# A change to a kernel

A Trainium2 kernel in raw Bass. Each change is traced through the code before it is run; then its result is given, and at the end why.

## The inputs

The reference program's inputs, by name, type and shape:

~~~text
x: float32 [1250, 1024]
src: int32 [20000]
dst: int32 [20000]
edge_type_8: int32 [20000]
L0_gnn_weight: float32 [8, 1024, 1024]
L0_gnn_root: float32 [1024, 1024]
L0_gnn_bias: float32 [1024]
L0_gnn_w_gate: float32 [2048, 1024]
L0_gnn_b_gate: float32 [1024]
L1_gnn_W: float32 [1024, 1024]
L1_gnn_b: float32 [1024]
~~~

## The kernel

This version passes the check below. Parts that the changes do not touch are left out, as marked.

~~~python
import concourse.bass as bass
from concourse import mybir
from contextlib import ExitStack
F32 = mybir.dt.float32
F32R = mybir.dt.float32r
# ... lines 6 to 12 stand in the diff
P = 128
N, D, R, E = 1250, 1024, 8, 20000
NT = (N + P - 1) // P
NPAD = NT * P
LAST = N - (NT - 1) * P
KT = D // P
# ... lines 19 to 26 stand in the diff
EPS = 1e-5
UNITS_Y = 2 * R
TILES_BODY = 2 * NT
# ... lines 30 to 42 stand in the diff
PLACE_TILE = 19
PLACE_TILES = 5
CHUNK = 16
CHUNKS = ECOL // CHUNK
SORT_TILES = PLACE_TILE + PLACE_TILES * CHUNKS
# ... lines 48 to 69 stand in the diff
    def link(self, ins):
        ins.then_inc(self.sem, 1)
        self.at = self.at + 1
        self.eng.wait_ge(self.sem, self.at)
def gnn_resnorm_kernel(nc, x, src, dst, edge_type, w_rel, w_root, b_root, w_gate, b_gate, w_gcn, b_gcn, out):
    def dram(name, shape, dt=F32):
        return nc.dram_tensor(name, shape, dt, kind="Internal").ap()
# ... lines 77 to 83 stand in the diff
    edge_d = dram("edge_rows", (2, E), F16)
    ctx = ExitStack()
    with ctx:
        KB = 1024
        base = (nc.sbuf_base + 63) // 64 * 64
# ... lines 89 to 94 left out
        def place(name, shape, dt, where, skip=0):
            return nc.alloc_sbuf_tensor_at(name, shape, dt, offset=at[where] + skip)
        def small(name, shape, dt):
            nonlocal base
            t = nc.alloc_sbuf_tensor_at(name, shape, dt, offset=base)
            size = mybir.dt.size(dt)
            for s in shape[1:]:
                size *= s
            base += (size + 31) // 32 * 32
            return t
# ... lines 105 to 108 left out
        WORK = place("WORK", [P, 7 * D], F32, "work")
        SPHI = place("SPHI", [P, 2 * D], F32R, "split_hi")
        SPLO = place("SPLO", [P, 2 * D], F32R, "split_lo")
        STAGE = place("STAGE", [P, 2, HW], F32, "stage")
        ONEHOT = place("ONEHOT", [P, SLOTS, P], F32R, "onehot")
# ... lines 114 to 125 left out
        BIAS_GCN = place("BIAS_GCN", [P, D], F32, "xt_hi", 4 * NPAD * 4)
# ... lines 127 to 132 left out
        sp_hi = SPHI[:, :].rearrange("p (r n) -> p r n", r=SLOTS)
# ... lines 134 to 142 stand in the diff
        XIN = WORK[:, 5 * D:7 * D].rearrange("p (r n) -> p r n", r=2)
        ROOT = WORK[:, 6 * D:7 * D]
# ... lines 145 to 160 left out
        DSTHOT = place("DSTHOT", [P, HOTS, NCOL], BF16, "split_hi")
        SRCHOT = place("SRCHOT", [P, HOTS, P], BF16, "raw_w", KB)
        TALLY = place("TALLY", [P, 2, NCOL], I32, "split_hi", HOTS * NCOL * 2)
        WORTH = place("WORTH", [P, ETILES], F32, "raw_w")
# ... lines 165 to 174 left out
        def field(name, shape, dt):
            nonlocal fields_at
            t = place(name, shape, dt, "work", fields_at)
            size = mybir.dt.size(dt)
            for s in shape[1:]:
                size *= s
            fields_at += (size + 31) // 32 * 32
            return t
# ... lines 183 to 188 left out
        CARRY = field("CARRY", [P, CHUNKS, NT], F32)
# ... lines 190 to 201 left out
        FIRST = field("FIRST", [EPART, CHUNK], F32)
        SHARE = field("SHARE", [EPART, CHUNK], F32)
# ... lines 204 to 210 stand in the diff
        RREC = place("RREC", [P, 2, RING, 4], I32, "records", 16 * ETILES)
        IOTA = small("IOTA", [P, P], F16)
# ... lines 213 to 220 stand in the diff
        COLS = place("COLS", [P, NCOL], F16, "early", 8 * ETILES + 4 * ECOL)
        T10 = place("T10", [P, 4, NT], F32, "onehot", 768)
        T10I = place("T10I", [P, NT], I32, "onehot", 928)
        DEG = place("DEG", [P, NT], F32, "onehot", 1792)
        DEG_MAX = small("DEG_MAX", [P, 1], F32)
        LARGE = small("LARGE", [1, 1], I32)
        STATS = small("STATS", [P, 2, 6], F32)
        MV = small("MV", [P, 2], F32)
        VAR = small("VAR", [P, 1], F32)
# ... lines 230 to 236 stand in the diff
            return ctx.enter_context(nc.semaphore(name))
# ... lines 238 to 254 left out
        rows_total = sem("rows_total")
        offsets = sem("offsets")
        pos_ready = sem("pos_ready")
# ... lines 258 to 269 left out
        hot_ready = sem("hot_ready")
        src_fields = sem("src_fields")
        src_hot_ready = sem("src_hot_ready")
        cells_done = sem("cells_done")
# ... lines 274 to 276 left out
        cells_taken = sem("cells_taken")
        cells_added = sem("cells_added")
# ... lines 279 to 292 stand in the diff
        u0_turned = sem("u0_turned")
# ... lines 294 to 345 left out
        def u_parts(t):
            cols = slice(HW, D) if t == 1 else slice(0, HW)
# ... lines 348 to 374 left out
        def after(eng, s, value):
            if not (isinstance(value, int) and value <= 0):
                eng.wait_ge(s, value)
        @block.sync
        def _(sp):
# ... lines 380 to 417 left out
            def load_root(t):
                sp.dma_start(ROOT.rearrange("p (h n) -> p h n", h=2), root_d[bass.ds(t * P, P), :, :]).then_inc(u_in, 16)
            def load_u(t):
                after(sp, u_ready, t)
                sp.dma_start(SUMS, agg_d[bass.ds(t * P, P), :]).then_inc(u_in, 16)
# ... lines 423 to 429 stand in the diff
                if t == 2:
# ... lines 431 to 434 left out
                for rows, part in ((GATE[t % 2].rearrange("p (h n) -> p h n", h=2), gate_d), (gate_upper_of(t), upper_d)):
                    sp.dma_start(rows, part[bass.ds(t * P, P), :, :]).then_inc(gate_in[t % 2], 16)
# ... lines 437 to 457 left out
                load_gate_slice(1, t)
# ... lines 459 to 467 stand in the diff
            load_gate(0)
# ... lines 469 to 479 left out
            def load_c(d, b):
                after(sp, c_split, d - 1)
                sp.dma_start(CIN[b][:, :], count_d[:, bass.ds(d * NPAD, NPAD)]).then_inc(c_in[b], 16)
# ... lines 483 to 505 left out
        def _(pool):
# ... lines 507 to 509 left out
            nc.gpsimd.affine_select(out=IDENT[:, :], in_=IDENT[:, :], compare_op=ALU.not_equal, fill=1.0, base=0,
                                    pattern=[[-1, P]], channel_multiplier=1).then_inc(consts, 1)
            nc.gpsimd.iota(IOTA[:, :], pattern=[[1, P]], base=0, channel_multiplier=0,
                           allow_small_or_imprecise_dtypes=True).then_inc(consts, 1)
            nc.gpsimd.iota(LANE[:, :], pattern=[[0, 1]], base=0, channel_multiplier=1,
                           allow_small_or_imprecise_dtypes=True).then_inc(consts, 1)
# ... lines 516 to 522 stand in the diff
            nc.gpsimd.memset(PADREC[:, :, 2:3].bitcast(F32), -1.0).then_inc(pad_set, 1)
# ... lines 524 to 548 left out
            for i in range(turns):
                pool.wait_ge(pos_ready, i + 1)
# ... lines 551 to 556 left out
            pool.dma_start(REC[:, :, :].rearrange("p t f -> p (t f)"),
                           rec_d.rearrange("(p t) f -> p (t f)", p=P)).then_inc(sorted_in, 16)
# ... lines 559 to 594 stand in the diff
# ... lines 595 to 624 left out
        def _(pe):
# ... lines 626 to 637 left out
            def gemm(i, jt, b, first_unit=False):
# ... lines 639 to 647 left out
                for k in range(4 * b, 4 * b + 4):
                    if first_unit and t == 0:
                        pe.wait_ge(w_split, k + 1)
                    for n, (lhs, rhs) in enumerate(((xhi, whi), (xhi, wlo), (xlo, whi))):
                        last = pe.matmul(PG[:, bank, :], lhs[:, k, t * P:(t + 1) * P], rhs[:, j % 2, k, :],
# ... lines 653 to 675 stand in the diff
# ... lines 676 to 714 left out
            def turn_u0(t):
# ... lines 716 to 719 left out
                slot = row_slot(rows_hi, t)
# ... lines 721 to 738 left out
            def half_tile(s):
# ... lines 740 to 744 left out
                t, h = divmod(s - STEPS_GEMM, 2)
# ... lines 746 to 757 stand in the diff
# ... lines 758 to 761 left out
            for q in range(2, SORT_TILES):
                for b in range(2):
                    gemm(q // TILES_BODY, q % TILES_BODY, b, first_unit=q < NT)
# ... lines 765 to 776 stand in the diff
                for k in range(KT // 2):
                    last = pe.transpose(PM[:, 0, k * P:(k + 1) * P], USUM[:, HW + k * P:HW + (k + 1) * P], IDENT[:, :])
# ... lines 779 to 908 left out
        def _(act):
# ... lines 910 to 916 left out
            def w_high(k, high, raw):
                nc.scalar.activation(high[:, k, :], raw[:, k, :], ACT.Copy).then_inc(w_hi, 1)
            def evac(i, jt):
# ... lines 920 to 923 left out
                nc.scalar.activation(STAGE[:, b, :], PG[:, jt % 4, :], ACT.Copy).then_inc(evac_done, 1)
            def store_y(i, jt):
# ... lines 926 to 928 left out
                act.dma_start(y_d[bass.ds(q * P, P), :], STAGE[:, b, :]).then_inc(y_out[b], 16)
            def w_high_next(i, jt):
                j, k = jt // NT, jt % NT - 1
                b = (j + 1) % 2
# ... lines 933 to 957 stand in the diff
            def take_upper(n):
                act.wait_ge(upper_done, n + 1)
                act.wait_ge(y_out[n % 2], 16 * ((UNITS_Y + 4) * NT // 2 + n // 2))
                nc.scalar.activation(STAGE[:, n % 2, :], PG[:, upper_bank(n), :], ACT.Copy).then_inc(upper_taken, 1)
            def store_upper(n):
                row = ((UNITS_Y + 4 + n % 2) * NT + n // 2) * P
                act.wait_ge(upper_taken, n + 1)
                act.dma_start(y_d[row:row + P, :], STAGE[:, n % 2, :]).then_inc(y_out[n % 2], 16)
            def tile_end(s):
# ... lines 967 to 971 left out
# ... lines 972 to 990 stand in the diff
# ... lines 991 to 993 left out
            for jt in range(TILES_BODY - 1):
                evac(0, jt)
                store_y(0, jt)
# ... lines 997 to 1006 stand in the diff
# ... lines 1007 to 1009 left out
                    nc.scalar.activation(gcn_hi[:, k, cols], gcn_raw_of(h, slice(k, k + 1))[:, 0, :], ACT.Copy).then_inc(gcn_high_done, 1)
            def u_high(t):
# ... lines 1012 to 1014 left out
                nc.scalar.activation(u_parts(t)[0], PM[:, 0, :], ACT.Copy).then_inc(u_hi, 1)
# ... lines 1016 to 1091 left out
        def _(dve):
# ... lines 1093 to 1135 left out
            def key_hots(c, b):
                cols = slice(c * CHUNK, (c + 1) * CHUNK)
# ... lines 1138 to 1141 left out
            def hot_chunk(c):
# ... lines 1143 to 1146 left out
                cols = slice(c * CHUNK, (c + 1) * CHUNK)
# ... lines 1148 to 1150 left out
            def take_histogram(c):
# ... lines 1152 to 1154 left out
                V.tensor_copy(BEFORE[0][:, c, :, :], PM[:, 2, 0:CHUNK * NT].rearrange("p (e g) -> p e g", e=CHUNK)).then_inc(hist_taken, 1)
            def degrees():
                take_histogram(CHUNKS - 1)
# ... lines 1158 to 1166 stand in the diff
                link(V.tensor_tensor(COUNT_16[:, 0, :], COUNT_I[:, 0, :], COUNT_I[:, 1, :], ALU.subtract))
# ... lines 1168 to 1175 left out
            def group_starts():
# ... lines 1177 to 1179 left out
                link(V.tensor_copy(T10[:, 1, :], T10I[:, :]))
                link(V.memset(T10[:, 2, 0:1], 0.0))
# ... lines 1182 to 1196 stand in the diff
                                     CARRY[:, c, :].unsqueeze(1).to_broadcast([P, CHUNK - 1, NT]), ALU.add))
                link(V.tensor_scalar(START_LOW[:, :, :], START_I[:, :, :], SPLIT - 1, None, ALU.bitwise_and))
# ... lines 1199 to 1203 left out
                V.tensor_scalar(LANEHOT[:, :, 0:EPART], EDGE_ROWS[:, 0, :].rearrange("p (e q) -> p e q", e=CHUNK), LANE[:, 0:1], None,
                                ALU.is_equal).then_inc(lanes_ready, 1)
            def ranks_a(c):
                cols = slice(c * CHUNK, (c + 1) * CHUNK)
# ... lines 1208 to 1224 left out
            def positions(c):
# ... lines 1226 to 1236 stand in the diff
                elif q == 1:
# ... lines 1238 to 1255 left out
                elif q >= PLACE_TILE:
                    c, part = divmod(q - PLACE_TILE, PLACE_TILES)
# ... lines 1258 to 1264 stand in the diff
                        ranks_b(c)
                    elif part == 3:
                        shares(c)
                    else:
# ... lines 1269 to 1276 stand in the diff
                V.tensor_reduce(DEG_MAX[:, :], DEG[:, :], AXIS_X, ALU.max).then_inc(deg_max_ready, 1)
# ... lines 1278 to 1283 left out
                V.tensor_scalar(t_half, t_dst, 1, None, ALU.arith_shift_right)
# ... lines 1285 to 1348 stand in the diff
                V.tensor_tensor(rows, rows, row_slot(rows_lo, t), ALU.add).then_inc(u0_summed, 1)
            def u0_low(t):
                dve.wait_ge(u0_hi, t + 1)
                V.tensor_tensor(turned_slot(xlo, t), PG[:, 0, :].rearrange("p (k n) -> p k n", n=P),
                                turned_slot(xhi, t).bitcast(F32), ALU.subtract).then_inc(u0_split, 1)
            def upper_gate_work(s):
                t, odd = divmod(s - (STEPS_GEMM - 7), 2)
                if 0 <= t < NT and not odd:
                    u0_sum(t)
# ... lines 1358 to 1374 stand in the diff
                    x_low(1)
# ... lines 1376 to 1381 left out
            def start_sums(run):
                dve.wait_ge(bias_in, run * 16 + 16)
                V.tensor_copy(U[:, 1:NT, :], U[:, 0:1, :].to_broadcast([P, NT - 1, HW])).then_inc(work_clear, 1)
                dve.wait_ge(work_clear, run + 1)
# ... lines 1386 to 1393 stand in the diff
            for row in raw[:4]:
                last = V.memset(row, 0.0)
            last.then_inc(rows_free, 1)
# ... lines 1397 to 1411 stand in the diff
                if t == 0:
# ... lines 1413 to 1416 left out
                V.tensor_tensor(USUM[:, HW:D], U[:, t, :], ROOT[:, HW:D], ALU.add).then_inc(u_ready, 1)
            def gcn_low(k):
# ... lines 1419 to 1421 left out
                V.tensor_tensor(gcn_lo[:, k, 0:HW], gcn_raw_of(0, slice(k, k + 1))[:, 0, :], gcn_hi[:, k, 0:HW].bitcast(F32),
                                ALU.subtract).then_inc(gcn_split[0], 1)
# ... lines 1424 to 1534 left out
            def counts_high(d, b):
# ... lines 1536 to 1540 left out
                V.tensor_copy(counts_of(d, b)[0], CIN[b][:, :]).then_inc(c_high, 1)
            def counts_low(d, b):
                dve.wait_ge(c_high, d + 1)
                high, low = counts_of(d, b)
                V.tensor_tensor(low, CIN[b][:, :], high.bitcast(F32), ALU.subtract).then_inc(c_split, 1)
# ... lines 1546 to 1548 left out
            def finish(d, b):
# ... lines 1550 to 1552 left out
                    return
# ... lines 1554 to 1560 stand in the diff
                dve.wait_ge(res_in[b], (d - b) * 8 + 16)
                link(V.scalar_tensor_tensor(y, y, 0.0, res[b], ALU.max, ALU.add))
                norm(y, out_ready, d + NT)
            def finish_halves(d, b):
                y = result[b]
                after(dve, out_done[b], (d - b) * 8)
                dve.wait_ge(res_in[b], (d - b) * 8 + 16)
# ... lines 1568 to 1574 stand in the diff
                link(last)
# ... lines 1576 to 1612 left out
~~~

## The check

Each version is built for the chip and then run in the instruction-level simulator with its race detector on. The run must end, and the outputs must be finite and agree with the reference within bounds. A version can fail by a data race, a semaphore race, a deadlock, NaN or inf, wrong values, a read of memory that it has not written, or a refusal by the build. The simulator fills memory that was never written with NaN and refuses most reads of bytes that still belong to an earlier tile.

## Change 1, to the kernel above

~~~diff
--- before.py
+++ after.py
@@ -6,7 +6,7 @@
 F16 = mybir.dt.float16
 BF16 = mybir.dt.bfloat16
 I32 = mybir.dt.int32
-I16 = mybir.dt.int16
+U16 = mybir.dt.uint16
 ALU = mybir.AluOpType
 ACT = mybir.ActivationFunctionType
 AXIS_X = mybir.AxisListType.X
@@ -19,8 +19,9 @@
 HW = 512
 EPART, ECOL = 125, E // 125
 EROWS = ECOL // 2
-NPAIR = (E // 2 + N // 2 + NT * (P - 1)) // P
-ETILES = 2 * NPAIR
+PER = 3
+NTRI = ((E + (PER - 1) * N) // PER + NT * (P - 1)) // P
+ETILES = PER * NTRI
 NKEY = NT * R
 FAR = 1 << 20
 RING = 8
@@ -30,13 +31,14 @@
 SUBSTEPS = 2 * TILES_BODY
 YROWS = R * NPAD
 NCOL = NPAD // 2
-HIGH_CELL = 1 << 16
+HIGH_CELL = 1 << 15
+ROUND = float(1 << 23)
 SPLIT = 1024
 EXACT = 256
-AHEAD = 2
-HOTS = 8
+HOTS = 2 * PER
 EARLY = 5
 SLOTS = 4
+RAWS = 8
 EDGE_TILE = 3
 HIST_TILE = 4
 PREFIX_TILE = 16
@@ -48,22 +50,21 @@
 SETUP_STEP = 148
 COUNT_FROM, COUNT_TO = 150, 216
 RUN0_FROM, RUN0_TO = 229, 315
-RUN1_FROM, RUN1_TO = 324, 413
+RUN1_FROM, RUN1_TO = 325, 413
 TURN0_STEP = 417
 SUMS0_STEP, ROWS1_STEP = 219, 321
 LEAD = 2
 STEPS_GEMM = SUBSTEPS * (UNITS_Y + 4) // 2
 STEPS_ALL = STEPS_GEMM + 2 * NT
-def spread(start, end, count=NPAIR):
+def spread(start, end, count=NTRI):
     steps = end - start
     bounds = [k * count // steps for k in range(steps + 1)]
     return {start + k: range(bounds[k], bounds[k + 1]) for k in range(steps)}
-COUNT_GROUPS = NPAIR // 2
-COUNT_PAIRS = {s: range(2 * these.start, 2 * these.stop) for s, these in spread(COUNT_FROM, COUNT_TO, COUNT_GROUPS).items()}
-RUN0_PAIRS = spread(RUN0_FROM, RUN0_TO)
-RUN1_PAIRS = spread(RUN1_FROM, RUN1_TO)
-def ahead(pairs):
-    return {s - LEAD: these for s, these in pairs.items()}
+COUNT_TRIS = spread(COUNT_FROM, COUNT_TO)
+RUN0_TRIS = spread(RUN0_FROM, RUN0_TO)
+RUN1_TRIS = spread(RUN1_FROM, RUN1_TO)
+def ahead(tris):
+    return {s - LEAD: these for s, these in tris.items()}
 class Chain:
     def __init__(self, eng, sem):
         self.eng, self.sem, self.at = eng, sem, 0
@@ -77,7 +78,7 @@
     y_d = dram("y", ((UNITS_Y + 6) * NPAD, HW))
     agg_d = dram("agg", (NPAD, HW))
     x1_d = dram("x1", (NPAD, D))
-    count_d = dram("edge_count", (P, NT * NPAD), I16)
+    count_d = dram("edge_count", (P, NT * NPAD), U16)
     hhi_d = dram("h_hi", (KT * P, D))
     hlo_d = dram("h_lo", (KT * P, D))
     rec_d = dram("records", (P * ETILES, 4), I32)
@@ -134,9 +135,9 @@
         sp_lo = SPLO[:, :].rearrange("p (r n) -> p r n", r=SLOTS)
         HST_HI = place("HST_HI", [P, D], F32R, "stage")
         HST_LO = place("HST_LO", [P, D], F32R, "xt_hi", (UT + D) * 4)
-        CIN = [place("CIN0", [P, NPAD], I16, "raw_w"), place("CIN1", [P, NPAD], I16, "stage")]
+        CIN = [place("CIN0", [P, NPAD], U16, "raw_w"), place("CIN1", [P, NPAD], U16, "stage")]
         U = WORK[:, 0:NT * HW].rearrange("p (g n) -> p g n", g=NT)
-        COUNT = WORK[:, 0:NT * NPAD // 2].bitcast(I16).rearrange("p (g n) -> p g n", g=NT)
+        COUNT = WORK[:, 0:NT * NPAD // 2].bitcast(U16).rearrange("p (g n) -> p g n", g=NT)
         RAW2 = place("RAW2", [P, 2, HW], F32, "raw_w")
         RAW3 = place("RAW3", [P, 2, HW], F32, "early")
         raw = [WORK[:, 5 * D + r * HW:5 * D + (r + 1) * HW] for r in range(4)] + [RAW2[:, 0, :], RAW2[:, 1, :], RAW3[:, 0, :], RAW3[:, 1, :]]
@@ -204,7 +205,8 @@
         O_POS = field("O_POS", [EPART, CHUNK], I32)
         O_LANE = field("O_LANE", [EPART, CHUNK], I32)
         O_TILE = field("O_TILE", [EPART, CHUNK], I32)
-        O_HALF = field("O_HALF", [EPART, CHUNK], I32)
+        O_THIRD = field("O_THIRD", [EPART, CHUNK], F32)
+        O_ROW = field("O_ROW", [EPART, CHUNK], F32)
         assert fields_at <= at["raw_w"] - at["work"] + 4 * KB
         KEY = place("KEY", [EPART, ECOL], F32, "onehot")
         REC = place("REC", [P, ETILES, 4], I32, "records")
@@ -213,8 +215,11 @@
         IDX = small("IDX", [P, 2, RING], I32)
         LANE = small("LANE", [P, 1], F32)
         IDENT = small("IDENT", [P, P], F32)
-        GROUP = small("GROUP", [1, NPAIR], I32)
+        GROUP = small("GROUP", [1, NTRI], I32)
         DINV = small("DINV", [P, NT], F32)
+        DINV_OUT = small("DINV_OUT", [P, NT], F32)
+        LANE_I = small("LANE_I", [P, 1], I32)
+        CELL_WORTH = small("CELL_WORTH", [P, 2], F32)
         SRC_LOC = place("SRC_LOC", [P, ETILES], F32, "early")
         CELL = place("CELL", [P, ETILES], F32, "early", 4 * ETILES)
         ADDR = place("ADDR", [EPART, ECOL], I32, "early", 8 * ETILES)
@@ -230,7 +235,7 @@
         RSTD = small("RSTD", [P, 1], F32)
         MINUS_HALF = small("MINUS_HALF", [P, NT], F32)
         assert base <= nc.sbuf_usable_end, (base, nc.sbuf_usable_end)
-        PAIRSUM = place("PAIRSUM", [1, 2, NPAIR], F32, "onehot", 1024)
+        TRISUM = place("TRISUM", [1, 2, NTRI], F32, "onehot", 1024)
         PG = ctx.enter_context(nc.psum_tensor("PG", [P, 4, HW], F32))
         PM = ctx.enter_context(nc.psum_tensor("PM", [P, 4, HW], F32))
         def sem(name):
@@ -279,14 +284,14 @@
         count_out = sem("count_out")
         work_clear = sem("work_clear")
         rows_free = sem("rows_free")
-        got = [sem(f"got{b}") for b in range(2 * SLOTS)]
+        got = [sem(f"got{b}") for b in range(RAWS)]
         row_scaled = sem("row_scaled")
-        pair_summed = sem("pair_summed")
+        row_added = sem("row_added")
         msg_hi = sem("msg_hi")
         msg_split = sem("msg_split")
-        pair_ready = sem("pair_ready")
-        pair_done = sem("pair_done")
-        pair_added = sem("pair_added")
+        tri_ready = sem("tri_ready")
+        tri_done = sem("tri_done")
+        tri_added = sem("tri_added")
         agg_out = sem("agg_out")
         u0_in = [sem(f"u0_in{b}") for b in range(4)]
         u0_summed = sem("u0_summed")
@@ -423,7 +428,7 @@
                 load_root(t)
             def load_gate(t):
                 if t == 0:
-                    sp.wait_ge(pair_done, 2 * NPAIR)
+                    sp.wait_ge(tri_done, 2 * NTRI)
                 if t == 1:
                     sp.wait_ge(u_ready, 2)
                     sp.wait_ge(u0_turned, NT)
@@ -459,9 +464,9 @@
             for t in range(NT // 2, KT):
                 sp.wait_ge(upper_done, 2 * (t - 2))
                 load_gate_slice(1, t)
-            sp.wait_ge(msg_split, 2 * NPAIR - 2)
+            sp.wait_ge(msg_split, 2 * NTRI - 2)
             load_root(0)
-            sp.wait_ge(msg_split, 2 * NPAIR - 1)
+            sp.wait_ge(msg_split, 2 * NTRI - 1)
             sp.dma_start(USUM[:, 0:HW], agg_d[0:P, :]).then_inc(sums0_in, 16)
             sp.wait_ge(u0_summed, NT)
             sp.dma_start(BIAS_GATE[:, :], b_gate.partition_broadcast(P)).then_inc(bias_gate_in, 16)
@@ -516,7 +521,7 @@
             nc.gpsimd.iota(COLS[:, :], pattern=[[1, NCOL]], base=0, channel_multiplier=0,
                            allow_small_or_imprecise_dtypes=True).then_inc(consts, 1)
             nc.gpsimd.memset(MINUS_HALF[:, :], -0.5).then_inc(consts, 1)
-            nc.gpsimd.iota(PAIRSUM[:, 1, :], pattern=[[P, NPAIR]], base=0, channel_multiplier=0,
+            nc.gpsimd.iota(TRISUM[:, 1, :], pattern=[[P, NTRI]], base=0, channel_multiplier=0,
                            allow_small_or_imprecise_dtypes=True).then_inc(consts, 1)
             nc.gpsimd.memset(PADREC[:, :, 0:1], FAR).then_inc(pad_set, 1)
             nc.gpsimd.memset(PADREC[:, :, 1:2], 0).then_inc(pad_set, 1)
@@ -559,36 +564,42 @@
             pool.wait_ge(sorted_in, 16)
             pool.wait_ge(deg_ready, 1)
             nc.gpsimd.tensor_tensor(DINV[:, :], DEG[:, :], MINUS_HALF[:, :], ALU.pow).then_inc(dinv_ready, 1)
-            def src_hot(pair):
-                after(pool, cells_done, pair + AHEAD + 1 - HOTS // 2)
-                for e in range(2):
-                    tile = 2 * pair + e
+            def src_hot(tri):
+                after(pool, cells_done, tri - 1)
+                for e in range(PER):
+                    tile = PER * tri + e
                     last = nc.gpsimd.tensor_scalar(SRCHOT[:, tile % HOTS, :], IOTA[:, 0:P], SRC_LOC[:, tile:tile + 1], None,
                                                    ALU.is_equal)
                 last.then_inc(src_hot_ready, 1)
             pool.wait_ge(src_fields, 1)
-            for pair in range(NPAIR):
-                src_hot(pair)
-            pool.wait_ge(cells_added, NPAIR + AHEAD)
+            for tri in range(NTRI):
+                src_hot(tri)
+            pool.wait_ge(cells_added, NTRI)
             pool.dma_start(count_d, COUNT.rearrange("p g n -> p (g n)")).then_inc(count_out, 16)
             def bias_into_sums(run):
                 pool.dma_start(U[:, 0, :], b_root[run * HW:(run + 1) * HW].partition_broadcast(P)).then_inc(bias_in, 16)
             pool.wait_ge(count_out, 16)
             bias_into_sums(0)
+            def row_free(row):
+                tri, e = divmod(row, PER)
+                if e == PER - 1:
+                    after(pool, msg_split, tri + 1)
+                else:
+                    after(pool, row_added, (PER - 1) * tri + e + 1)
             for run in range(2):
                 for b in range(2):
                     pool.wait_ge(y_out[b], 16 * R * NT // 2 * (run + 1))
                 pool.wait_ge(rows_free, run + 1)
                 for tile in range(ETILES):
-                    pair = tile // 2 + run * NPAIR
-                    after(pool, msg_split if tile % 2 else pair_summed, pair - (SLOTS - 1))
+                    row_free(run * ETILES + tile - RAWS)
                     pool.sem_inc(passed_pool, 1)
+                    slot = (run * ETILES + tile) % RAWS
                     pool.indirect_dma_start(
-                        out=raw[tile % (2 * SLOTS)], out_offset=None, in_=y_d[0:(run + 1) * YROWS, :],
+                        out=raw[slot], out_offset=None, in_=y_d[0:(run + 1) * YROWS, :],
                         in_offset=bass.IndirectOffsetOnAxis(ap=REC[:, tile, 0:1], axis=0),
-                        bounds_check=(run + 1) * YROWS - 1, oob_is_err=False).then_inc(got[tile % (2 * SLOTS)], 16)
+                        bounds_check=(run + 1) * YROWS - 1, oob_is_err=False).then_inc(got[slot], 16)
                 if run == 0:
-                    pool.wait_ge(pair_added, NPAIR)
+                    pool.wait_ge(tri_added, NTRI)
                     pool.dma_start(agg_d[0:NPAD, :].rearrange("(g p) n -> p g n", p=P), U).then_inc(agg_out, 16)
                     pool.wait_ge(agg_out, 16)
                     bias_into_sums(1)
@@ -653,23 +664,24 @@
                                          start=(k == 0 and n == 0), stop=(k == KT - 1 and n == 2))
                 if b == 1:
                     last.then_inc(gemm_done, 1)
-            def count_pair(pair, n):
-                pe.wait_ge(hot_ready, pair + 1)
-                pe.wait_ge(src_hot_ready, pair + 1)
-                pe.wait_ge(cells_taken, pair + (AHEAD - 1))
-                for e in range(2):
+            def count_tri(tri):
+                pe.wait_ge(hot_ready, tri + 1)
+                pe.wait_ge(src_hot_ready, tri + 1)
+                after(pe, cells_taken, tri - 1)
+                for e in range(PER):
+                    slot = (PER * tri + e) % HOTS
                     for h in range(2):
-                        last = pe.matmul(PM[:, 2 * (n % 2) + h, 0:NCOL // 2], SRCHOT[:, (2 * n + e) % HOTS, :],
-                                         DSTHOT[:, (2 * n + e) % HOTS, h * (NCOL // 2):(h + 1) * (NCOL // 2)],
-                                         start=(e == 0), stop=(e == 1))
+                        last = pe.matmul(PM[:, 2 * (tri % 2) + h, 0:NCOL // 2], SRCHOT[:, slot, :],
+                                         DSTHOT[:, slot, h * (NCOL // 2):(h + 1) * (NCOL // 2)],
+                                         start=(e == 0), stop=(e == PER - 1))
                 last.then_inc(cells_done, 1)
-            def message_pair(pair, slot, run):
-                pair = pair + run * NPAIR
-                pe.wait_ge(pair_ready, pair + 1)
-                pe.wait_ge(msg_split, pair + 1)
-                after(pe, pair_added, pair + 1 - SLOTS)
+            def message_tri(tri, run):
+                slot, tri = tri % SLOTS, tri + run * NTRI
+                pe.wait_ge(tri_ready, tri + 1)
+                pe.wait_ge(msg_split, tri + 1)
+                after(pe, tri_added, tri + 1 - SLOTS)
                 pe.matmul(PM[:, slot, :], ONEHOT[:, slot, :], sp_hi[:, slot, :], start=True, stop=False)
-                pe.matmul(PM[:, slot, :], ONEHOT[:, slot, :], sp_lo[:, slot, :], start=False, stop=True).then_inc(pair_done, 1)
+                pe.matmul(PM[:, slot, :], ONEHOT[:, slot, :], sp_lo[:, slot, :], start=False, stop=True).then_inc(tri_done, 1)
             def turn_edges():
                 pe.wait_ge(edge_cast, 1)
                 pe.wait_ge(x_split, 2 * 4)
@@ -746,12 +758,11 @@
                 if h == 0 and t + 1 < NT:
                     turn_u0(t + 1)
                 gate_upper(t, h)
-            def steps(start, end, pairs={}, pair_step=None):
+            def steps(start, end, tris={}, tri_step=None):
                 for s in range(start, end):
                     half_tile(s)
-                    for pair in pairs.get(s, ()):
-                        pair_step(pair, pair)
-            pe.sem_inc(cells_done, AHEAD)
+                    for tri in tris.get(s, ()):
+                        tri_step(tri)
             turn_x(0)
             turn_x(1)
             for b in range(2):
@@ -765,12 +776,12 @@
                 if q + 2 < NT:
                     turn_x(q + 2)
                 sort_matmuls(q)
-            steps(2 * SORT_TILES, RUN0_FROM, COUNT_PAIRS, count_pair)
+            steps(2 * SORT_TILES, RUN0_FROM, COUNT_TRIS, count_tri)
             pe.wait_ge(deg_max_ready, 1)
-            pe.wait_ge(cells_taken, NPAIR + AHEAD)
+            pe.wait_ge(cells_taken, NTRI)
             pe.transpose(PM[:, 3, 0:P], DEG_MAX[:, 0:1].to_broadcast([P, P]), IDENT[:, :]).then_inc(deg_max_turned, 1)
-            steps(RUN0_FROM, RUN1_FROM, RUN0_PAIRS, lambda pair, n: message_pair(pair, n % SLOTS, 0))
-            steps(RUN1_FROM, TURN0_STEP, RUN1_PAIRS, lambda pair, n: message_pair(pair, n % SLOTS, 1))
+            steps(RUN0_FROM, RUN1_FROM, RUN0_TRIS, lambda tri: message_tri(tri, 0))
+            steps(RUN1_FROM, TURN0_STEP, RUN1_TRIS, lambda tri: message_tri(tri, 1))
             def turn_u(t):
                 pe.wait_ge(u_ready, t + 1)
                 after(pe, u_split, t)
@@ -933,25 +944,27 @@
                 if 0 <= k < KT:
                     act.wait_ge(w_in[b][k], 16 * (i + j + 1))
                     w_high(k, whi[:, b, :, :], wraw[:, b, :, :])
-            def scale_row(pair, slot, run):
-                act.wait_ge(got[2 * slot], 16 * (run * NPAIR // SLOTS + pair // SLOTS + 1))
-                nc.scalar.activation(raw[2 * slot], raw[2 * slot], ACT.Copy,
-                                     scale=REC[:, 2 * pair, 1:2].bitcast(F32)).then_inc(row_scaled, 1)
-            def msg_high(pair, slot, run):
-                act.wait_ge(pair_summed, run * NPAIR + pair + 1)
-                after(act, pair_done, run * NPAIR + pair + 1 - SLOTS)
-                nc.scalar.activation(sp_hi[:, slot, :], raw[2 * slot + 1], ACT.Copy).then_inc(msg_hi, 1)
-            def message(pair, run):
-                if pair == 0:
-                    scale_row(0, 0, run)
-                if pair + 1 < NPAIR:
-                    scale_row(pair + 1, (pair + 1) % SLOTS, run)
-                msg_high(pair, pair % SLOTS, run)
-            def take_counts(pair, n):
-                act.wait_ge(cells_done, pair + (1 + AHEAD))
-                act.wait_ge(cells_added, pair + (AHEAD - 1))
-                nc.scalar.activation(TALLY[:, n % 2, :].rearrange("p (h n) -> p h n", h=2),
-                                     PM[:, 2 * (n % 2):2 * (n % 2) + 2, 0:NCOL // 2], ACT.Copy).then_inc(cells_taken, 1)
+            def scale_row(tri, run):
+                row = run * ETILES + PER * tri
+                act.wait_ge(got[row % RAWS], 16 * (row // RAWS + 1))
+                nc.scalar.activation(raw[row % RAWS], raw[row % RAWS], ACT.Copy,
+                                     scale=REC[:, PER * tri, 1:2].bitcast(F32)).then_inc(row_scaled, 1)
+            def msg_high(tri, run):
+                n, row = run * NTRI + tri, run * ETILES + PER * tri + PER - 1
+                act.wait_ge(row_added, (PER - 1) * (n + 1))
+                after(act, tri_done, n + 1 - SLOTS)
+                nc.scalar.activation(sp_hi[:, tri % SLOTS, :], raw[row % RAWS], ACT.Copy).then_inc(msg_hi, 1)
+            def message(tri, run):
+                if tri == 0:
+                    scale_row(0, run)
+                if tri + 1 < NTRI:
+                    scale_row(tri + 1, run)
+                msg_high(tri, run)
+            def take_counts(tri):
+                act.wait_ge(cells_done, tri + 1)
+                after(act, cells_added, tri - 1)
+                nc.scalar.activation(TALLY[:, tri % 2, :].rearrange("p (h n) -> p h n", h=2),
+                                     PM[:, 2 * (tri % 2):2 * (tri % 2) + 2, 0:NCOL // 2], ACT.Copy, scale=2.0).then_inc(cells_taken, 1)
             def u0_high(t):
                 act.wait_ge(u0_turned, t + 1)
                 nc.scalar.activation(turned_slot(xhi, t), PG[:, 0, :].rearrange("p (k n) -> p k n", n=P), ACT.Copy).then_inc(u0_hi, 1)
@@ -972,19 +985,18 @@
                 w_high_next(i, jt)
                 if s <= STEPS_GEMM:
                     store_y(i, jt)
-            def steps(start, end, pairs={}, run=None):
+            def steps(start, end, tris={}, run=None):
                 for s in range(start, end):
                     if s % 2 == 0:
                         tile_end(s)
                     if s > STEPS_GEMM:
                         take_upper(s - STEPS_GEMM - 1)
                         store_upper(s - STEPS_GEMM - 1)
-                    for pair in pairs.get(s, ()):
+                    for tri in tris.get(s, ()):
                         if run is None:
-                            take_counts(pair, pair)
+                            take_counts(tri)
                         else:
-                            message(pair, run)
-            act.sem_inc(cells_taken, AHEAD)
+                            message(tri, run)
             x_high(0)
             for k in range(KT):
                 if k == 2:
@@ -997,10 +1009,10 @@
                 if jt + 2 < NT:
                     x_high(jt + 2)
                 w_high_next(0, jt)
-            steps(SUBSTEPS, RUN0_FROM - LEAD, COUNT_PAIRS)
+            steps(SUBSTEPS, RUN0_FROM - LEAD, COUNT_TRIS)
             act.wait_ge(sorted_in, 16)
-            steps(RUN0_FROM - LEAD, RUN1_FROM - LEAD, ahead(RUN0_PAIRS), 0)
-            steps(RUN1_FROM - LEAD, TURN0_STEP, ahead(RUN1_PAIRS), 1)
+            steps(RUN0_FROM - LEAD, RUN1_FROM - LEAD, ahead(RUN0_TRIS), 0)
+            steps(RUN1_FROM - LEAD, TURN0_STEP, ahead(RUN1_TRIS), 1)
             def gcn_high(h, ks):
                 cols = slice(h * HW, (h + 1) * HW)
                 for k in ks:
@@ -1158,9 +1170,8 @@
                 link(V.tensor_reduce(DEG[:, :], PM[:, 3, 0:NKEY].rearrange("p (g r) -> p g r", g=NT), AXIS_X, ALU.add))
                 V.tensor_scalar(DEG[:, :], DEG[:, :], 1.0, None, ALU.add).then_inc(deg_ready, 1)
                 dve.wait_ge(deg_ready, 1)
-                link(V.tensor_copy(T10I[:, :], DEG[:, :]))
-                link(V.tensor_scalar(T10I[:, :], T10I[:, :], 1, None, ALU.logical_shift_right))
-                V.tensor_copy(T10[:, 0, :], T10I[:, :]).then_inc(rows_total, 1)
+                link(V.tensor_scalar(T10[:, 0, :], DEG[:, :], 1.0 / PER, None, ALU.mult))
+                V.tensor_scalar(T10[:, 0, :], T10[:, 0, :], ROUND, ROUND, ALU.add, ALU.subtract).then_inc(rows_total, 1)
                 link(V.tensor_copy(COUNT_I[:, 0, :], PM[:, 3, 0:NKEY]))
                 link(V.tensor_scalar(COUNT_I[:, 1, :], COUNT_I[:, 0, :], SPLIT - 1, None, ALU.bitwise_and))
                 V.tensor_copy(COUNT_16[:, 1, :], COUNT_I[:, 1, :])
@@ -1182,15 +1193,15 @@
                 for g in range(1, NT):
                     link(V.tensor_tensor(T10[:, 2, g:g + 1], T10[:, 2, g - 1:g], T10[:, 1, g - 1:g], ALU.add))
                 link(V.tensor_tensor(T10[:, 3, :], PM[:, 0, 0:NT], T10[:, 2, :], ALU.add))
-                link(V.scalar_tensor_tensor(CARRY[:, :, :], T10[:, 3, :].unsqueeze(1).to_broadcast([P, CHUNKS, NT]), 2.0,
+                link(V.scalar_tensor_tensor(CARRY[:, :, :], T10[:, 3, :].unsqueeze(1).to_broadcast([P, CHUNKS, NT]), float(PER),
                                             CARRY[:, :, :], ALU.mult, ALU.add))
-            def pair_groups():
+            def tri_groups():
                 dve.wait_ge(consts, 6)
-                link(V.memset(PAIRSUM[:, 0, :], 0.0))
+                link(V.memset(TRISUM[:, 0, :], 0.0))
                 for g in range(1, NT):
-                    link(V.scalar_tensor_tensor(PAIRSUM[:, 0, :], PAIRSUM[:, 1, :], T10[0:1, 2, g:g + 1], PAIRSUM[:, 0, :],
+                    link(V.scalar_tensor_tensor(TRISUM[:, 0, :], TRISUM[:, 1, :], T10[0:1, 2, g:g + 1], TRISUM[:, 0, :],
                                                 ALU.is_ge, ALU.add))
-                link(V.tensor_copy(GROUP[:, :], PAIRSUM[:, 0, :]))
+                link(V.tensor_copy(GROUP[:, :], TRISUM[:, 0, :]))
             def chunk_starts(c):
                 V.tensor_copy(START_I[:, 0, :], CARRY[:, c, :])
                 link(V.tensor_tensor(START_I[:, 1:CHUNK, :], BEFORE[0][:, c, 0:CHUNK - 1, :],
@@ -1226,11 +1237,14 @@
                 cols = slice(c * CHUNK, (c + 1) * CHUNK)
                 V.reciprocal(REC[0:EPART, cols, 1].bitcast(F32), SHARE[:, :])
                 link(V.tensor_tensor(O_POS[:, :], FIRST[:, :], RANK[:, :], ALU.add))
-                V.tensor_scalar(O_LANE[:, :], O_POS[:, :], 1, P - 1, ALU.logical_shift_right, ALU.bitwise_and)
-                V.tensor_scalar(O_HALF[:, :], O_POS[:, :], 1, None, ALU.bitwise_and)
-                link(V.tensor_scalar(O_TILE[:, :], O_POS[:, :], 8, 1, ALU.logical_shift_right, ALU.logical_shift_left))
-                link(V.tensor_tensor(O_TILE[:, :], O_TILE[:, :], O_HALF[:, :], ALU.add))
-                V.scalar_tensor_tensor(ADDR[:, cols], O_LANE[:, :], float(ETILES), O_TILE[:, :], ALU.mult, ALU.add).then_inc(pos_ready, 1)
+                link(V.tensor_scalar(O_THIRD[:, :], O_POS[:, :], 1.0, 1.0 / PER, ALU.subtract, ALU.mult))
+                link(V.tensor_scalar(O_ROW[:, :], O_THIRD[:, :], ROUND, ROUND, ALU.add, ALU.subtract))
+                V.tensor_copy(O_LANE[:, :], O_ROW[:, :])
+                link(V.scalar_tensor_tensor(O_THIRD[:, :], O_ROW[:, :], -float(PER), O_POS[:, :], ALU.mult, ALU.add))
+                V.tensor_scalar(O_TILE[:, :], O_LANE[:, :], 7, None, ALU.logical_shift_right)
+                link(V.tensor_scalar(O_LANE[:, :], O_LANE[:, :], P - 1, None, ALU.bitwise_and))
+                link(V.scalar_tensor_tensor(O_THIRD[:, :], O_TILE[:, :], float(PER), O_THIRD[:, :], ALU.mult, ALU.add))
+                V.scalar_tensor_tensor(ADDR[:, cols], O_LANE[:, :], float(ETILES), O_THIRD[:, :], ALU.mult, ALU.add).then_inc(pos_ready, 1)
             def sort_step(q):
                 if q == 0:
                     edge_rows()
@@ -1258,7 +1272,7 @@
                     if part == 0:
                         chunk_starts(c)
                         if c == 0:
-                            pair_groups()
+                            tri_groups()
                     elif part == 1:
                         ranks_a(c)
                     elif part == 2:
@@ -1269,8 +1283,12 @@
                         positions(c)
             def clear_counts():
                 link(V.memset(WORK[:, 0:NT * NPAD // 2].bitcast(I32), 0))
+                link(V.tensor_copy(LANE_I[:, :], LANE[:, :]))
+                link(V.tensor_scalar(LANE_I[:, :], LANE_I[:, :], 1, None, ALU.bitwise_and))
+                V.tensor_scalar(CELL_WORTH[:, 0:1], LANE_I[:, :], -1.0, 2.0, ALU.mult, ALU.add)
+                link(V.tensor_scalar(CELL_WORTH[:, 1:2], LANE_I[:, :], 0.5, 0.5, ALU.mult, ALU.add))
                 for g in range(NT):
-                    last = V.tensor_copy(COUNT[:, g, g * P:(g + 1) * P], IDENT[:, :])
+                    last = V.tensor_scalar(COUNT[:, g, g * P:(g + 1) * P], IDENT[:, :], CELL_WORTH[:, 0:1], None, ALU.mult)
                 link(last)
             def count_setup():
                 dve.wait_ge(deg_ready, 1)
@@ -1285,64 +1303,65 @@
                 link(V.tensor_scalar(t_odd, t_dst, 1, None, ALU.bitwise_and))
                 V.tensor_scalar(WORTH[:, :], t_odd, float(HIGH_CELL - 1), 1.0, ALU.mult, ALU.add)
                 link(V.scalar_tensor_tensor(CELL[:, :], t_grp, float(P // 2), t_half, ALU.mult, ALU.add))
-            def count_hot(pair, n):
-                after(dve, cells_done, pair + AHEAD + 1 - HOTS // 2)
-                for e in range(2):
-                    s = (2 * n + e) % HOTS
-                    tile = bass.ds(pair * 2 + e, 1)
-                    last = V.tensor_scalar(DSTHOT[:, s, :], COLS[:, :], CELL[:, tile], WORTH[:, tile], ALU.is_equal, ALU.mult)
+            def count_hot(tri):
+                after(dve, cells_done, tri - 1)
+                for e in range(PER):
+                    tile = PER * tri + e
+                    last = V.tensor_scalar(DSTHOT[:, tile % HOTS, :], COLS[:, :], CELL[:, tile:tile + 1], WORTH[:, tile:tile + 1],
+                                           ALU.is_equal, ALU.mult)
                 last.then_inc(hot_ready, 1)
-            def group_of(pair):
-                return dve.value_load(GROUP[0:1, bass.ds(pair, 1)], min_val=0, max_val=NT - 1)
-            def count_add(pair, n):
-                g = group_of(pair)
-                dve.wait_ge(cells_taken, pair + 1 + AHEAD)
+            def group_of(tri):
+                return dve.value_load(GROUP[0:1, tri:tri + 1], min_val=0, max_val=NT - 1)
+            def count_add(tri):
+                g = group_of(tri)
+                dve.wait_ge(cells_taken, tri + 1)
                 acc = COUNT[:, bass.ds(g, 1), :].rearrange("p a n -> p (a n)")
-                V.tensor_tensor(acc, acc, TALLY[:, n % 2, :].bitcast(I16), ALU.add).then_inc(cells_added, 1)
-                dve.wait_ge(cells_added, pair + 1 + AHEAD)
-            def msg_sum(pair, slot, run):
-                dve.wait_ge(got[2 * slot + 1], 16 * (run * NPAIR // SLOTS + pair // SLOTS + 1))
-                dve.wait_ge(row_scaled, run * NPAIR + pair + 1)
-                V.scalar_tensor_tensor(raw[2 * slot + 1], raw[2 * slot + 1], REC[:, 2 * pair + 1, 1:2].bitcast(F32),
-                                       raw[2 * slot], ALU.mult, ALU.add).then_inc(pair_summed, 1)
-                V.tensor_scalar(ONEHOT[:, slot, :], IOTA[:, 0:P], REC[:, 2 * pair, 2:3].bitcast(F32), None,
-                                ALU.is_equal).then_inc(pair_ready, 1)
-            def msg_low(pair, slot, run):
-                dve.wait_ge(msg_hi, run * NPAIR + pair + 1)
-                V.tensor_tensor(sp_lo[:, slot, :], raw[2 * slot + 1], sp_hi[:, slot, :].bitcast(F32),
+                V.tensor_tensor(acc, acc, TALLY[:, tri % 2, :].bitcast(U16), ALU.add).then_inc(cells_added, 1)
+                dve.wait_ge(cells_added, tri + 1)
+            def count_step(tri):
+                if tri > 0:
+                    count_add(tri - 1)
+                if tri + 1 < NTRI:
+                    count_hot(tri + 1)
+                else:
+                    count_add(tri)
+            def add_row(tri, e, run):
+                row, n = run * ETILES + PER * tri + e, run * NTRI + tri
+                this = raw[row % RAWS]
+                dve.wait_ge(got[row % RAWS], 16 * (row // RAWS + 1))
+                if e == 1:
+                    dve.wait_ge(row_scaled, n + 1)
+                else:
+                    dve.wait_ge(row_added, (PER - 1) * n + e - 1)
+                V.scalar_tensor_tensor(this, this, REC[:, PER * tri + e, 1:2].bitcast(F32), raw[(row - 1) % RAWS], ALU.mult,
+                                       ALU.add).then_inc(row_added, 1)
+            def msg_hot(tri):
+                V.tensor_scalar(ONEHOT[:, tri % SLOTS, :], IOTA[:, 0:P], REC[:, PER * tri, 2:3].bitcast(F32), None,
+                                ALU.is_equal).then_inc(tri_ready, 1)
+            def msg_low(tri, run):
+                row, slot = run * ETILES + PER * tri + PER - 1, tri % SLOTS
+                dve.wait_ge(msg_hi, run * NTRI + tri + 1)
+                V.tensor_tensor(sp_lo[:, slot, :], raw[row % RAWS], sp_hi[:, slot, :].bitcast(F32),
                                 ALU.subtract).then_inc(msg_split, 1)
-            def msg_add(pair, n, run):
-                g = group_of(pair)
-                dve.wait_ge(pair_done, pair + (run * NPAIR + 1))
+            def msg_add(tri, run):
+                g = group_of(tri)
+                dve.wait_ge(tri_done, tri + (run * NTRI + 1))
                 acc = U[:, bass.ds(g, 1), :].rearrange("p a n -> p (a n)")
-                V.tensor_tensor(acc, acc, PM[:, n % SLOTS, :], ALU.add).then_inc(pair_added, 1)
-                dve.wait_ge(pair_added, pair + (run * NPAIR + 1))
-            def count_hots(group):
-                for pair in (2 * group, 2 * group + 1):
-                    count_hot(pair, pair)
-            def count_adds(group):
-                for pair in (2 * group, 2 * group + 1):
-                    count_add(pair, pair)
-            def count_step(pair):
-                group, odd = divmod(pair, 2)
-                if odd:
-                    return
-                if group > 0:
-                    count_adds(group - 1)
-                if group + 1 < COUNT_GROUPS:
-                    count_hots(group + 1)
-                else:
-                    count_adds(group)
-            def message_step(pair, run):
-                if run == 1 and pair == 0:
+                V.tensor_tensor(acc, acc, PM[:, tri % SLOTS, :], ALU.add).then_inc(tri_added, 1)
+                dve.wait_ge(tri_added, tri + (run * NTRI + 1))
+            def message_step(tri, run):
+                if run == 1 and tri == 0:
                     start_sums(1)
-                msg_sum(pair, pair % SLOTS, run)
-                if pair >= SLOTS - 1:
-                    msg_add(pair - (SLOTS - 1), pair - (SLOTS - 1), run)
-                msg_low(pair, pair % SLOTS, run)
+                add_row(tri, 1, run)
+                msg_hot(tri)
+                for e in range(2, PER):
+                    add_row(tri, e, run)
+                if tri >= SLOTS - 1:
+                    msg_add(tri - (SLOTS - 1), run)
+                msg_low(tri, run)
             def last_adds(run):
-                for pair in range(NPAIR - (SLOTS - 1), NPAIR):
-                    msg_add(pair, pair, run)
+                for tri in range(NTRI - (SLOTS - 1), NTRI):
+                    msg_add(tri, run)
             def u0_sum(t):
                 dve.wait_ge(u0_in[t % 4], 32 * (t // 4 + 1))
                 rows = row_slot(rows_hi, t)
@@ -1358,17 +1377,16 @@
                 t, odd = divmod(s - (STEPS_GEMM - 2), 2)
                 if 0 <= t < NT and not odd:
                     u0_low(t)
-            def steps(start, end, pairs={}, pair_step=None, messages={}, run=None):
+            def steps(start, end, tris={}, tri_step=None, messages={}, run=None):
                 for s in range(start, end):
-                    for pair in pairs.get(s, ()):
-                        pair_step(pair)
+                    for tri in tris.get(s, ()):
+                        tri_step(tri)
                     if s % 2 == 0 and s % SUBSTEPS > 0:
                         w_low_next(s // SUBSTEPS, s % SUBSTEPS // 2 - 1)
                     if s >= STEPS_GEMM - 12:
                         upper_gate_work(s)
-                    for pair in messages.get(s, ()):
-                        message_step(pair, run)
-            dve.sem_inc(cells_added, AHEAD)
+                    for tri in messages.get(s, ()):
+                        message_step(tri, run)
             x_low(0)
             for k in range(KT):
                 if k == 2:
@@ -1386,8 +1404,8 @@
             clear_counts()
             steps(2 * SORT_TILES + 1, SETUP_STEP)
             count_setup()
-            count_hots(0)
-            steps(SETUP_STEP, SUMS0_STEP, COUNT_PAIRS, count_step)
+            count_hot(0)
+            steps(SETUP_STEP, SUMS0_STEP, COUNT_TRIS, count_step)
             for row in raw[4:]:
                 V.memset(row, 0.0)
             dve.wait_ge(count_out, 16)
@@ -1397,15 +1415,16 @@
             start_sums(0)
             steps(SUMS0_STEP, RUN0_FROM - LEAD)
             dve.wait_ge(dinv_ready, 1)
+            link(V.tensor_scalar(DINV_OUT[:, :], DINV[:, :], CELL_WORTH[:, 1:2], None, ALU.mult))
             dve.wait_ge(deg_max_turned, 1)
             link(V.tensor_reduce(DEG_MAX[0:1, :], PM[0:1, 3, 0:P], AXIS_X, ALU.max))
             V.tensor_scalar(LARGE[:, :], DEG_MAX[0:1, :], float(EXACT), None, ALU.is_gt).then_inc(large_ready, 1)
-            steps(RUN0_FROM - LEAD, RUN0_TO, messages=ahead(RUN0_PAIRS), run=0)
+            steps(RUN0_FROM - LEAD, RUN0_TO, messages=ahead(RUN0_TRIS), run=0)
             last_adds(0)
             steps(RUN0_TO, ROWS1_STEP)
             V.tensor_scalar(REC[:, :, 0], REC[:, :, 0], float(YROWS), None, ALU.add).then_inc(rows_free, 1)
             steps(ROWS1_STEP, RUN1_FROM - LEAD)
-            steps(RUN1_FROM - LEAD, RUN1_TO, messages=ahead(RUN1_PAIRS), run=1)
+            steps(RUN1_FROM - LEAD, RUN1_TO, messages=ahead(RUN1_TRIS), run=1)
             last_adds(1)
             def make_u(t):
                 dve.wait_ge(u_in, t * 32 + 16)
@@ -1554,7 +1573,7 @@
                 dve.wait_ge(conv_done, d + 1)
                 after(dve, out_done[b], (d - b) * 8)
                 for h in range(2):
-                    last = V.scalar_tensor_tensor(y[:, h * HW:(h + 1) * HW], PG[:, 2 * b + h, :], DINV[:, bass.ds(d, 1)],
+                    last = V.scalar_tensor_tensor(y[:, h * HW:(h + 1) * HW], PG[:, 2 * b + h, :], DINV_OUT[:, bass.ds(d, 1)],
                                                   BIAS_GCN[:, h * HW:(h + 1) * HW], ALU.mult, ALU.add)
                 last.then_inc(conv_read, 1)
                 dve.wait_ge(conv_read, d + 1)
@@ -1568,7 +1587,7 @@
                 for h in range(2):
                     half = y[:, h * HW:(h + 1) * HW]
                     dve.wait_ge(conv_done, d + h + 1)
-                    link(V.scalar_tensor_tensor(half, PG[:, 2 * b + h, :], DINV[:, d:d + 1], BIAS_GCN[:, h * HW:(h + 1) * HW],
+                    link(V.scalar_tensor_tensor(half, PG[:, 2 * b + h, :], DINV_OUT[:, d:d + 1], BIAS_GCN[:, h * HW:(h + 1) * HW],
                                                 ALU.mult, ALU.add))
                     link(V.scalar_tensor_tensor(half, half, 0.0, res[b][:, h * HW:(h + 1) * HW], ALU.max, ALU.add))
                     last = V.bn_stats(STATS[:, h, :], half)
~~~

### Trace

1. The hunks in the diff's order.
- I16 becomes U16 for `count_d`, `CIN` and `COUNT`.
- `NPAIR` becomes `NTRI`, with `PER = 3`; `HIGH_CELL`, `ROUND`, `HOTS`, `RAWS` and `RUN1_FROM` are set.
- Small tensors are added: `O_THIRD`, `O_ROW`, `DINV_OUT`, `LANE_I`, `CELL_WORTH`.
- Semaphores are renamed, `pair_summed` gives way to `row_added`, and the `AHEAD` priming increments go.
- SP thresholds become `tri_done` 2*NTRI and `msg_split` 2*NTRI-2 and 2*NTRI-1.
- Pool: `src_hot`, `row_free`, and gather slots taken modulo 8 over both runs.
- PE: `count_tri` and `message_tri`. ACT: `scale_row`, `msg_high`, `take_counts` with scale 2.0.
- DVE: thirds arithmetic, diagonal weights, count steps, `add_row`, `msg_low`, `msg_add`, and `DINV_OUT` in the finish.

2. Sizes. NT = 10 and NPAD = 1280. NTRI = ((20000 + 2500)//3 + 1270)//128 = 8770//128 = 68. ETILES = 204, and two runs give rows 0..407. The old values were NPAIR = 92 and ETILES = 184. The per-node row count is round((c+1)/3): c = 0 gives 0, c = 1, 2, 3 give 1, c = 4 gives 2. That is the ceiling of c/3, so 68 tris hold every group.

3. Does the count pipeline hold without its priming? `HOTS` is 6, so tri t uses slots (3t)%6 onward and shares them with t-2. `after(dve, cells_done, tri - 1)` and the same line on Pool demand that t-2 is done. PE waits `cells_taken` >= t-1 before banks 2*(t%2) and 2*(t%2)+1, and ACT waits `cells_added` >= t-1 before `TALLY[t%2]`. For t = 0 and 1 the waits vanish. For t = 30 the values are 29. At t = 67 DVE does `count_add(66)`, then `count_add(67)`, reaching 68, which Pool awaits as `cells_added` >= NTRI. No cycle appears: `count_hot(t+1)` needs `cells_done` >= t, and the PE has all it needs for tri t-1.

4. Is the packed count correct? PSUM holds a + b*2^15. With at most 384 edges, 384*2^15 is about 12.6 million, below 2^24, so it is exact. Scale 2.0 gives 2a in the low half and b in the high half. Even destinations therefore count double. The diagonal uses `CELL_WORTH[:, 0:1]` = 2 for even and 1 for odd, and `DINV_OUT` uses 0.5 and 1. The three agree, and both worth columns are written before the link that precedes their use.

5. Gather slots. Row r uses slot r%8, and `got` is awaited at 16*(r//8+1). Row 8 needs row 0 free: divmod(0,3) = (0,0), `row_added` >= 1, which is the add that read row 0. Row 10 needs row 2: `msg_split` >= 1. Run 1 starts at row 204, slot 4, with `got` at 16*26, and rows 4, 12, ..., 196 give 25 earlier increments of that slot. The reuse rule closes.

6. Chain within a tri. `add_row(e=1)` waits `row_scaled` n+1, and e=2 waits `row_added` 2n+1. `msg_high` waits 2(n+1), and `msg_low` waits `msg_hi` n+1. `msg_add` for tri-3 precedes `msg_low`, and PE reuse of bank tri%4 waits `tri_added`. 68%4 = 0, so the slot sequence continues evenly between runs.

7. SP reuses raw storage at the end of run 1:
`sp.wait_ge(msg_split, 2 * NTRI - 2)` then `load_root(0)`, whose DMA writes `ROOT = WORK[:, 6 * D:7 * D]`.
`raw` begins with `WORK[:, 5 * D + r * HW:...]`. With HW = 512 and D = 1024, r = 2 starts at 6D and r = 3 at 6D+512. ROOT is exactly raw[2] and raw[3]. Are their last users finished at the threshold?
- Old: the last pairs were 90 (raw 4, 5) and 91 (raw 6, 7). The last user of raw 2, 3 was pair 89, n = 181, and `msg_split` >= 182 covered it.
- New: tri 67 has rows 405, 406, 407, slots 5, 6, 7. Tri 66 has rows 402, 403, 404, slots 2, 3, 4. Its n is 68+66 = 134, and it is done only at `msg_split` >= 135.
- The threshold is 134, which says only that n = 133 (rows 399..401, slots 7, 0, 1) has finished.

8. Does anything else order the root DMA behind tri 66? Row 402's gather waits only for row 394, and row 403's for row 395; neither involves SP. ACT scales raw[2] in `scale_row(66, 1)`. DVE reads raw[2] and writes raw[3] in `add_row(66, 1, 1)`, then reads raw[3] in `add_row(66, 2, 1)`. In DVE program order these follow `msg_low(65, 1)`, the very instruction that raises `msg_split` to 134. SP's earlier printed waits are on `upper_done` up to 10, from gate work on the PE; the printed `half_tile` lines tie nothing there to these DVE reads. None of the printed waits links `row_added` for tri 66 to SP. The root write overlaps those accesses on every schedule that the printed waits allow. The suspicion stands as a data race on raw[2] and raw[3].

9. The next SP threshold, 2*NTRI-1 = 135, comes after tri 66 and before tri 67, which uses slots 5..7. Slots 0 and 1 had last users 400 and 401, so they are free by then. The exact placement of `USUM` is left out.

10. Does the rounding in `positions` work? For pos = 3, (3-1)/3 = 0.667 rounds to 1. For pos = 2, 0.333 rounds to 0. For pos = 0 the value is -0.333, and 2^23 - 0.333 lies below 2^23, where fp32 spacing is 0.5. It becomes 8388607.5, so `O_ROW` is -0.5. Then `O_THIRD` = -3*(-0.5) + 0 = 1.5, and `ADDR` becomes 1 or 2 instead of 0. The old shifts by one show that positions start at 0, so position 0 exists. Its record lands on another record's place, while tile 0 of lane 0 keeps the pad destination -1. `ONEHOT` takes that -1, and one row of three messages is lost.

11. Weighing. Two faults stand. The rounding fault misplaces the record of position 0. The ROOT load against tri 66 follows from the printed slots and waits, and the race detector should meet it during the run, before any comparison. The forecast is a data race.

Verdict before the run: it fails with a data race (chance of passing: 4 in 100).

### Result

The version was refused by the build.

~~~text
AssertionError: SBUF tensor CELL_133 offset=220080 not aligned to 32
  line 1629, in kernel: gnn_resnorm_kernel(nc, *args)
  line 224, in gnn_resnorm_kernel: CELL = place("CELL", [P, ETILES], F32, "early", 4 * ETILES)
  line 97, in place: return nc.alloc_sbuf_tensor_at(name, shape, dt, offset=at[where] + skip)
~~~

## Trying a fix

The message says that `CELL` starts at 220080, off a 32-byte boundary. Its skip is 4 * ETILES. `PER = 3` makes ETILES 204, hence 816 bytes, 16 over a multiple of 32; the old 184 gave 736, a multiple. Rounding the skip gives 832, but `CELL` would then end at 1648, inside `ADDR` at 1632. Moving `ADDR` and `COLS` too keeps the three apart, and one rounded pitch serves all three. The other printed skips are aligned. The refusal also hides the faults of steps 7 and 10, which are independent of it and are mended here: `load_root(0)` must wait for tri 66, which is `msg_split` 135, and `ROUND` needs fp32 spacing 1 on both sides, which 3 * 2^22 has and 2^23 lacks below itself.

~~~diff
--- before.py
+++ after.py
@@ -23,4 +23,5 @@
 NTRI = ((E + (PER - 1) * N) // PER + NT * (P - 1)) // P
 ETILES = PER * NTRI
+EPITCH = (4 * ETILES + 31) // 32 * 32
 NKEY = NT * R
 FAR = 1 << 20
@@ -33,5 +34,5 @@
 NCOL = NPAD // 2
 HIGH_CELL = 1 << 15
-ROUND = float(1 << 23)
+ROUND = float(3 << 22)
 SPLIT = 1024
 EXACT = 256
@@ -222,7 +223,7 @@
         CELL_WORTH = small("CELL_WORTH", [P, 2], F32)
         SRC_LOC = place("SRC_LOC", [P, ETILES], F32, "early")
-        CELL = place("CELL", [P, ETILES], F32, "early", 4 * ETILES)
-        ADDR = place("ADDR", [EPART, ECOL], I32, "early", 8 * ETILES)
-        COLS = place("COLS", [P, NCOL], F16, "early", 8 * ETILES + 4 * ECOL)
+        CELL = place("CELL", [P, ETILES], F32, "early", EPITCH)
+        ADDR = place("ADDR", [EPART, ECOL], I32, "early", 2 * EPITCH)
+        COLS = place("COLS", [P, NCOL], F16, "early", 2 * EPITCH + 4 * ECOL)
         T10 = place("T10", [P, 4, NT], F32, "onehot", 768)
         T10I = place("T10I", [P, NT], I32, "onehot", 928)
@@ -465,5 +466,5 @@
                 sp.wait_ge(upper_done, 2 * (t - 2))
                 load_gate_slice(1, t)
-            sp.wait_ge(msg_split, 2 * NTRI - 2)
+            sp.wait_ge(msg_split, 2 * NTRI - 1)
             load_root(0)
             sp.wait_ge(msg_split, 2 * NTRI - 1)
~~~

The skips become 832, 1664 and 2304, all multiples of 32, and `COLS` ends at 3584, within the 4096 bytes that `RAW3` takes at "early". The later SP wait adds no cycle: the next line already asks for 135, and DVE awaits the root load's `u_in` only in `make_u`, after `last_adds(1)`. With the new `ROUND`, position 0 gives row 0. What remains is the left-out region table, the end of SBUF, and waits in left-out lines that may still count in pairs. A pass is somewhat likelier than not. Chance of passing: 60 in 100.

The patched version passed the check.

The run confirms that the aligned offsets build and that the patched version passes in the simulator; it was not run on a chip. The patch cures the fault and keeps the change, for 32 bytes of padding. No run tested the `msg_split` or `ROUND` hunk alone. "must wait for tri 66, which is `msg_split` 135" asks too much: `row_added` at 270 is enough, so the overlap with `msg_low(66, 1)` is given up.

## Why change 1 failed

The rule is the builder's own: its assertion asks that an SBUF tensor's offset be a multiple of 32 bytes. A skip of four bytes per tile keeps it only while the tile count is a multiple of 8. Before the change, `2 * NPAIR` with `NPAIR` = 92 met that. No printed line rounded the skip, but the old `got` wait of run 1, `16 * (run * NPAIR // SLOTS + pair // SLOTS + 1)`, counted right only with `NPAIR` a multiple of 4, which makes the tile count a multiple of 8.

On a chip. The build refuses this version, so no program exists and nothing reaches a chip.

The trace in hindsight. The place no step visited is `4 * ETILES` in the placement of `CELL`. Step 2 computed `ETILES` but did not carry it into the byte offsets that use it, so their alignment was assumed. The code rounds `small` and `field` sizes by `(size + 31) // 32 * 32`, while `place` adds `skip` unrounded, which hinted at the rule.

Steps 7 and 10 named two further faults. The refusal came before either could show, and no run tested either alone; the patched version mends both.

Step 8 went too far in listing `scale_row(66, 1)` among the unordered accesses. ACT issues it before `msg_high(65, 1)`, in a strict FIFO queue, and `msg_low(65, 1)` waits for the latter. The exposed accesses are the two `add_row` calls on DVE and the gather of row 403 into raw[3], whose `got` is first awaited by `add_row(66, 1, 1)`; step 8 mentioned that gather but left its write out of the overlap. Its "on every schedule" is also unproved.

To carry over. When a change alters a count such as `ETILES`, recompute every explicit byte offset formed from it, checking that each tensor's final offset is a multiple of 32 as the builder's assertion requires and that neighbours in use at the same time do not overlap.
